# A change to a kernel

A Trainium2 kernel in raw Bass. Each change is traced through the code before it is run; then its result is given, and at the end why.

## The inputs

The reference program's inputs, by name, type and shape:

~~~text
x: float32 [8, 256, 256]
ctx_1024: float32 [8, 256, 256]
mask_BxSxS2_ik1: int32 [8, 256, 256]
L0_xattn_Wq: float32 [256, 256]
L0_xattn_bq: float32 [256]
L0_xattn_Wk: float32 [256, 256]
L0_xattn_bk: float32 [256]
L0_xattn_Wv: float32 [256, 256]
L0_xattn_bv: float32 [256]
L0_xattn_Wo: float32 [256, 256]
L0_xattn_bo: float32 [256]
L0_ffn_router_W: float32 [256, 8]
L0_ffn_router_b: float32 [8]
L0_ffn_W1: float32 [8, 256, 1024]
L0_ffn_b1: float32 [8, 1024]
L0_ffn_W2: float32 [8, 1024, 256]
L0_ffn_b2: float32 [8, 256]
L1_xattn_w_q: float32 [1024, 256]
L1_xattn_w_k: float32 [1024, 256]
L1_xattn_w_v: float32 [1024, 256]
L1_xattn_w_o: float32 [256, 1024]
L1_ffn_gate_w: float32 [8, 256]
L1_ffn_w1: float32 [8, 1024, 256]
L1_ffn_w2: float32 [8, 256, 1024]
L1_ffn_w3: float32 [8, 1024, 256]
L2_ffn_CB: float32 [256, 256]
L2_ffn_SCB: float32 [256]
L2_ffn_bias: float32 [256]
L3_xattn_Wq: float32 [256, 256]
L3_xattn_bq: float32 [256]
L3_xattn_Wk: float32 [256, 256]
L3_xattn_bk: float32 [256]
L3_xattn_Wv: float32 [256, 256]
L3_xattn_bv: float32 [256]
L3_ffn_w1: float32 [1024, 256]
L3_ffn_conv_w: float32 [1024, 1, 3]
L3_ffn_conv_b: float32 [1024]
L3_ffn_w2: float32 [256, 1024]
~~~

## The kernel

This version passes the check below. Parts that the changes do not touch are left out, as marked.

~~~python
from contextlib import ExitStack, contextmanager
import concourse.bass as bass
from concourse import mybir
F32 = mybir.dt.float32
F32R = mybir.dt.float32r
BF16 = mybir.dt.bfloat16
I32 = mybir.dt.int32
U32 = mybir.dt.uint32
ALU = mybir.AluOpType
ACT = mybir.ActivationFunctionType
AX = mybir.AxisListType
P = 128
B, S, D = 8, 256, 256
DK = D // P
TT = B * S // P
TB = S // P
H = 16
# ... lines 18 to 40 left out
def layer_norm(nc, top, tag, x, xt, ident, first=None, router=None):
    SLOTS = 2
    with top.stage() as ctx:
        def sb(name, shape, dt=F32):
            return ctx.enter_context(nc.sbuf_tensor(tag + name, shape, dt))
# ... lines 46 to 54 left out
        block = ctx.enter_context(nc.Block())
# ... lines 56 to 63 left out
        def _(dve):
# ... lines 65 to 70 left out
            dve.tensor_tensor(diff[:, :], stats[:, :, 1], stats[:, :, 4], ALU.subtract).then_inc(comb, 1)
# ... lines 72 to 92 left out
            for b in range(B):
                if b >= SLOTS and not router:
                    dve.wait_ge(transposed, b - SLOTS + 1)
                for t in range(b * TB, (b + 1) * TB):
                    dve.tensor_scalar(xn[:, t if router else t % (SLOTS * TB), :], x[:, t, :], mean[:, t:t + 1],
                                      rstd[:, t:t + 1], ALU.subtract, ALU.mult).then_inc(normed, 1)
        @block.tensor
        def _(pe):
# ... lines 101 to 119 left out
            if router:
                logits(B - 1).then_inc(logits_done, 1)
        @block.scalar
        def _(act):
            act.wait_ge(comb, 6)
            act.activation(root[:, :], vareps[:, :], ACT.Sqrt).then_inc(rooted, 1)
            for b in range(B):
                act.wait_ge(transposed, b + 1)
                act.activation(xt[:, :, b * S:(b + 1) * S], tp[:, b % SLOTS, :, :], ACT.Copy).then_inc(evacuated, 1)
# ... lines 129 to 132 left out
def attention0(nc, top, x, xt, io, consts):
    G, NG, W = 4, H // 4, 32
    U = H // 2
# ... lines 136 to 139 left out
    with top.stage() as ctx:
        def sb(name, shape, dt=F32):
            return ctx.enter_context(nc.sbuf_tensor("a0_" + name, shape, dt))
        wq, wk, wv = (sb(n, [P, DK, D]) for n in ("wq", "wk", "wv"))
# ... lines 144 to 153 left out
        V = sb("V", [P, 2, TB, H, W])
        top_s = sb("top_s", [P, TB, H])
        mpart, mrest = sb("mpart", [H, 3, S], BF16), sb("mrest", [H, S])
        pT = sb("pT", [P, 2, 2, TB, S])
# ... lines 158 to 160 left out
        ps = ctx.enter_context(nc.psum_tensor("a0_ps", [P, 8, 512], F32))
# ... lines 162 to 175 left out
        block = ctx.enter_context(nc.Block())
# ... lines 177 to 189 left out
        def _(sp):
            sp.sem_inc(stacked, 16)
            sp.sem_inc(mrow_landed, 16)
            def load(b, s):
                sp.wait_ge(v_proj, b + 1)
# ... lines 195 to 218 left out
            def feed(b, s):
                sp.wait_ge(pv_done, b * U + 2)
# ... lines 221 to 239 left out
        def _(pe):
            pe.sem_inc(v_proj, 2)
            pe.sem_inc(pv_done, 2)
# ... lines 243 to 245 left out
            def project(b, s, half, left=1):
                pe.wait_ge(ctx_in[s], half * 16 + 16)
                pe.wait_ge(norm_done, left)
                for n, (w, src, done) in enumerate(((wq, xt, q_proj), (wk, ctxT, k_proj))):
# ... lines 250 to 254 left out
                    mm.then_inc(done, 1)
# ... lines 256 to 260 left out
                mm.then_inc(v_proj, 1)
            def scores(b, s, before):
# ... lines 263 to 266 left out
                for u in range(U):
                    if u >= 2:
                        pe.wait_ge(max_done, b * U + (u - 1))
                    elif before is not None:
                        pe.wait_ge(exp_done, before * U + (U - 1 + u))
                    for j in range(2):
                        h, bank = 2 * u + j, ps[:, 2 * (u % 2) + j, :]
# ... lines 274 to 278 left out
                    mm.then_inc(s_ready, 1)
# ... lines 280 to 284 left out
            def weigh(b, s):
                pe.wait_ge(mrow_landed, (b + 1) * 48 + 16)
                pe.wait_ge(v_out, b + 1)
                for u in range(U + 1):
                    if u < U:
                        if u >= 2:
                            pe.wait_ge(exp_done, b * U + (u - 1))
                        else:
                            pe.wait_ge(max_done, b * U + (U - 1 + u))
                        for j in range(2):
                            h, bank = 2 * u + j, ps[:, 2 * (u % 2) + j, :]
# ... lines 296 to 301 left out
                    if u > 0:
                        m = u - 1
                        n, g0 = m // 2, 2 * (m % 2)
                        pe.wait_ge(exp_done, b * U + (m + 1))
# ... lines 306 to 311 left out
                        mm.then_inc(pv_done, 1)
# ... lines 313 to 317 left out
            def output(b):
# ... lines 319 to 324 left out
            def batch(b, s, half, last):
# ... lines 326 to 330 left out
                pe.wait_ge(v_out, b + 1 if last else b + 2)
                pe.wait_ge(lo_done, b * 2 + 2 if last else b * 2 + 4)
# ... lines 333 to 341 left out
        def _(pool):
# ... lines 343 to 350 left out
            def batch(b, s, half, last):
                if not last:
                    pool.wait_ge(pv_done, b * U + 2)
# ... lines 354 to 356 left out
        def _(act):
            act.wait_ge(weights, 16 * 7)
            def split(b, first=False):
# ... lines 360 to 362 left out
                for n, done in enumerate((q_proj, k_proj)):
                    act.wait_ge(done, b + 1)
# ... lines 365 to 368 left out
                for n in range(2):
                    act.wait_ge(rest_done, b * 2 + (n + 1))
                    act.activation(part[:, 1, n, :, :], rest[:, n, :, :], ACT.Copy).then_inc(mid_done, 1)
            def split_maxima(b):
                act.wait_ge(mt_ready, b + 1)
                act.wait_ge(mrow_landed, b * 48 + 16)
                act.mul(mpart[:, 0, :], ps[0:H, 4, 0:S], -1.0).then_inc(mhi_done, 1)
                act.wait_ge(mrest_done, b + 1)
                act.activation(mpart[:, 1, :], mrest[:, :], ACT.Copy).then_inc(mmid_done, 1)
            def batch(b, s, half, last):
                if not last:
                    split(b + 1)
                for u in range(U):
                    act.wait_ge(st_ready, b * U + (u + 1))
                    act.wait_ge(pv_done, b * U + (u + 1))
                    act.activation(pT[:, u % 2, :, :, :].rearrange("p j t n -> p j (t n)"),
                                   ps[:, 2 * (u % 2):2 * (u % 2) + 2, :], ACT.Exp,
                                   scale=float(D0) ** -0.5).then_inc(exp_done, 1)
                if not last:
# ... lines 388 to 392 left out
        def _(dve):
# ... lines 394 to 396 left out
            for s in range(2):
                dve.memset(V[:, s, :, :, :], 0.0).then_inc(ones_set, 1)
# ... lines 399 to 401 left out
            dve.memset(V[:, :, :, :, D0:D0 + 1].rearrange("p s t h w -> p (s t) h w"), 1.0).then_inc(ones_set, 1)
            dve.wait_ge(weights, 16 * 7)
            def prepare(b, s, half):
# ... lines 405 to 408 left out
                for n in range(2):
                    dve.wait_ge(hi_done, b * 2 + (n + 1))
                    for c in range(DK):
                        a = dve.scalar_tensor_tensor(out=rest[:, n, c, :], in0=ps[:, 6 + n, c * S:(c + 1) * S],
                                                     scalar=bqk[:, n, c:c + 1], in1=part[:, 0, n, c, :],
                                                     op0=ALU.add, op1=ALU.subtract)
                    a.then_inc(rest_done, 1)
                for n in range(2):
                    dve.wait_ge(mid_done, b * 2 + (n + 1))
                    dve.tensor_tensor(part[:, 2, n, :, :], rest[:, n, :, :], part[:, 1, n, :, :], ALU.subtract
                                      ).then_inc(lo_done, 1)
                dve.wait_ge(v_proj, b + 3)
                dve.wait_ge(ones_set, 5)
                dve.tensor_tensor(V[:, s, :, :, 0:D0], ps[:, 6, :].rearrange("p (t h w) -> p t h w", t=TB, h=H),
                                  bv[:, :].rearrange("p (h w) -> p h w", h=H).unsqueeze(1).to_broadcast([P, TB, H, D0]),
                                  ALU.add).then_inc(v_out, 1)
            def reciprocals(b):
                dve.wait_ge(sums_landed, b * (16 * G) + 16 * G)
                dve.reciprocal(recip[:, :], sums[:, :]).then_inc(recip_done, 1)
            def maxima(b, before):
                for u in range(U):
                    if u == 3 and before is not None:
                        reciprocals(before)
                    dve.wait_ge(s_ready, b * U + (u + 1))
                    dve.tensor_reduce(top_s[:, :, 2 * u:2 * u + 2].rearrange("p t j -> p j t"),
                                      ps[:, 2 * (u % 2):2 * (u % 2) + 2, :].rearrange("p j (t k) -> p j t k", t=TB),
                                      AX.X, ALU.max).then_inc(max_done, 1)
            def split_maxima(b):
                dve.wait_ge(mhi_done, b + 1)
                dve.scalar_tensor_tensor(out=mrest[:, :], in0=ps[0:H, 4, 0:S], scalar=-1.0, in1=mpart[:, 0, :],
                                         op0=ALU.mult, op1=ALU.subtract).then_inc(mrest_done, 1)
                dve.wait_ge(mmid_done, b + 1)
                dve.tensor_tensor(mpart[:, 2, :], mrest[:, :], mpart[:, 1, :], ALU.subtract).then_inc(mlo_done, 1)
            def batch(b, s, half, last):
                if not last:
                    dve.wait_ge(pv_done, b * U + 2)
                    prepare(b + 1, 1 - s, half)
                for c in range(2):
                    dve.wait_ge(pv_done, b * U + (4 * c + 6))
                    dve.wait_ge(l_ready, b * 2 + 1)
                    dve.tensor_copy(oraw[:, 2 * c:2 * c + 2, :].rearrange("p a n -> p (a n)"), ps[:, 4 + c, :]
                                    ).then_inc(o_out, 1)
                if last:
                    reciprocals(b)
                else:
                    maxima(b + 1, b)
                for c in range(2):
                    dve.wait_ge(l_ready, b * 2 + (c + 2))
                    dve.wait_ge(wo_ready, b + 1)
                    dve.tensor_tensor(onorm[:, 2 * c:2 * c + 2, :].rearrange("p a n -> p (a n)"),
                                      oraw[:, 2 * c:2 * c + 2, :].rearrange("p a n -> p (a n)"), ps[:, 6 + c, :],
                                      ALU.mult).then_inc(norm_done, 1)
                if not last:
                    split_maxima(b + 1)
                dve.wait_ge(wo_ready, b + 2)
                xs = x[:, bass.ds(b * TB, TB), :]
                dve.tensor_tensor(xs, ps[:, 5, :].rearrange("p (t d) -> p t d", t=TB), xs, ALU.add
                                  ).then_inc(resid_done, 1)
            prepare(0, 0, 0)
            maxima(0, None)
            split_maxima(0)
            every_batch(dve, batch)
# ... lines 471 to 479 stand in the diff
        high = [sb("w%s_high" % n, [P, DK, H * W], F32R) for n in "qkv"] + [sb("wo_high", [P, U, D], F32R)]
        low = [sb("w%s_low" % n, [P, DK, H * W], F32R) for n in "qkv"] + [sb("wo_low", [P, U, D], F32R)]
# ... lines 482 to 489 stand in the diff
        prob, pT = (work[:, i * 4 * TRI:(i + 1) * 4 * TRI].rearrange("p (s i n) -> p s i n", s=2, i=2)
                    for i in range(2))
        in_V = V[:, :, :, :].rearrange("p t h w -> p (t h w)")
        raw = [r.rearrange("p (a n) -> p a n", a=w.shape[1])
# ... lines 494 to 507 stand in the diff
        block = ctx.enter_context(nc.Block())
        def every_step(engine, step):
            for n in range(OUT):
                step(0, n)
            with engine.Fori(0, B // 2 - 1) as pair:
                for n in range(OUT, OUT + 2 * U):
                    step(pair, n)
            for n in range(OUT + (B - 2) * U, OUT + B * U):
                step(0, n)
        def is_unit(n):
            return 0 <= n < B * U
        def upto(pair, n, each=1, of=1):
            return pair * (2 * U // of * each) + (n + 1) * each
        @block.sync
        def _(sp):
# ... lines 523 to 525 left out
            for n, (name, w_in, before) in enumerate((("a1_wq", wq_in, None), ("a1_wk", wk_in, None),
                                                      ("a1_wv", wv_in, wq_split), ("a1_wo", wo_in, wk_split))):
                if before is not None:
                    sp.wait_ge(before, 1)
                sp.dma_start(raw[n], io[name].rearrange("k p n -> p k n")).then_inc(w_in, 16)
                if n < 2:
                    load(n, n)
            with sp.Fori(0, B // 2 - 1) as pair:
                for s in range(2):
                    sp.wait_ge(src_split, pair * 4 + (2 * s + 2))
                    load(pair * 2 + (2 + s), s)
        @block.tensor
        def _(pe):
            pe.sem_inc(wo_ready, 12)
            def three(out, left, right, start=True, stop=True):
                todo = [(a, b, c) for a, b in PASSES for c in range(len(left[0]))]
                for i, (a, b, c) in enumerate(todo):
                    mm = pe.matmul(out, left[a][c], right[b][c], start=start and i == 0,
                                   stop=stop and i == len(todo) - 1)
# ... lines 545 to 559 stand in the diff
                pe.wait_ge(o_low, upto(pair, m // U * U + c0 + 1))
                if m == 0:
                    pe.wait_ge(wo_split, 1)
                if m % U == 0:
                    pe.wait_ge(resid_done, 1 + upto(pair, m // U - 1, 1, U))
                for c in (c0, c0 + 1):
                    mm = three(ps[:, OB, t * S:(t + 1) * S],
                               [[a[:, m // U % 2 * U + c, t * P:(t + 1) * P]] for a in o], [[w[:, c, :]] for w in wo],
                               start=(c == 0), stop=(c == U - 1))
                mm.then_inc(wo_ready, 1)
# ... lines 570 to 578 stand in the diff
                                          consts["ident"][:, :])
# ... lines 580 to 596 stand in the diff
                if u % U == 0:
                    pe.wait_ge(src_split, upto(pair, u // U, 2, U))
# ... lines 599 to 625 stand in the diff
        @block.scalar
        def _(act):
            def split(pair, b):
# ... lines 629 to 635 stand in the diff
            split(0, 0)
            for n, (w_in, done) in ((1, (wk_in, wk_high)), (2, (wv_in, wv_high)), (3, (wo_in, wo_high))):
                act.wait_ge(w_in, 16)
                act.activation(high[n][:, :, :], raw[n], ACT.Copy).then_inc(done, 1)
            def turned(pair, u):
                act.wait_ge(t_ready, upto(pair, u))
                if u >= 2:
                    act.wait_ge(pv_done, upto(pair, u - 2))
                act.activation(pT[:, u % 2, 0, :], ps[:, TB_, 0:TRI], ACT.Copy).then_inc(t_out0, 1)
            def exps(pair, u):
                s = u % 2
                act.wait_ge(s_ready, upto(pair, u))
                act.wait_ge(bias_done, upto(pair, u))
                if u == 0:
                    act.wait_ge(wo_split, 1)
                if u >= 2:
                    act.wait_ge(t_ready, upto(pair, u - 2))
                    act.wait_ge(recip_done, upto(pair, u - 2))
# ... lines 654 to 689 stand in the diff
                    split(pair, (n + 6) // U)
            every_step(act, step)
# ... lines 692 to 700 stand in the diff
            dve.tensor_tensor(low[0][:, :, :], raw[0], high[0][:, :, :], ALU.subtract).then_inc(wq_split, 1)
            dve.wait_ge(wk_high, 1)
            dve.tensor_tensor(low[1][:, :, :], raw[1], high[1][:, :, :], ALU.subtract).then_inc(wk_split, 1)
            dve.wait_ge(wv_high, 1)
            dve.tensor_tensor(low[2][:, :, :], raw[2], high[2][:, :, :], ALU.subtract).then_inc(wv_split, 1)
            def out_parts(pair, u):
# ... lines 707 to 715 stand in the diff
                dve.tensor_tensor(xs, ps[:, OB, :].rearrange("p (t d) -> p t d", t=TB), xs, ALU.add
                                  ).then_inc(resid_done, 1)
            def turned(pair, u):
                dve.wait_ge(t_ready, upto(pair, u))
                if u >= 2:
                    dve.wait_ge(pv_done, upto(pair, u - 2))
                dve.tensor_copy(pT[:, u % 2, 1, :], ps[:, TB_ + 1, 0:TRI]).then_inc(t_out1, 1)
            def maxima(pair, u):
                s = u % 2
                dve.wait_ge(s_ready, upto(pair, u))
                if u >= 2:
# ... lines 727 to 743 stand in the diff
                if u >= 2:
                    dve.wait_ge(shares_done, upto(pair, u - 2, TB))
# ... lines 746 to 768 stand in the diff
                    parts(pair, n)
            every_step(dve, step)
        @block.gpsimd
        def _(pool):
            def split(pair, b):
                s = b % 2
                pool.wait_ge(src_high, upto(pair, b, 2, U))
                pool.tensor_tensor(src[:, s, 1, 1, :, :], ctx_raw[:, s, :, :], src[:, s, 1, 0, :, :], ALU.subtract
                                   ).then_inc(src_split, 1)
                pool.tensor_tensor(src[:, s, 0, 1, :, :], xt[:, :, bass.ds(pair * (2 * S) + b * S, S)],
                                   src[:, s, 0, 0, :, :], ALU.subtract).then_inc(src_split, 1)
            def shares(pair, u):
                s = u % 2
                pool.wait_ge(recip_done, upto(pair, u))
                for t in range(TB):
                    part = prob[:, s, :, t * P:(P if t == 0 else TRI)]
                    pool.tensor_tensor(part, part, recip[:, s, t, :].unsqueeze(2).to_broadcast([P, 2, P * (t + 1)]),
# ... lines 786 to 793 stand in the diff
                    pool.wait_ge(wo_high, 1)
                    pool.tensor_tensor(low[3][:, :, :], raw[3], high[3][:, :, :], ALU.subtract).then_inc(wo_split, 1)
            every_step(pool, step)
def chained(engine, sem):
    count = [0]
    def step(ins):
        count[0] += 1
        ins.then_inc(sem, 1)
        engine.wait_ge(sem, count[0])
    return step
def gates0(nc, top, logits, hot, weight, consts):
    with top.stage() as ctx:
        def sb(name, shape, dt=F32):
            return ctx.enter_context(nc.sbuf_tensor("g0_" + name, shape, dt))
        bias, rank = consts["rb0"], consts["rank"]
# ... lines 809 to 811 left out
        block = ctx.enter_context(nc.Block())
        def over_e(a):
            return a[:, :].unsqueeze(2).to_broadcast([P, TT, E])
        def over_t(a):
            return a[:, :].unsqueeze(1).to_broadcast([P, TT, E])
        @block.scalar
        def _(act):
            act.wait_ge(shifted, 1)
            act.activation(ex[:, :, :], lb[:, :, :], ACT.Exp).then_inc(exped, 1)
        @block.vector
        def _(dve):
            step = chained(dve, chain)
            step(dve.tensor_tensor(lb[:, :, :], logits[:, :, :], over_t(bias), ALU.add))
            step(dve.tensor_reduce(m[:, :], lb[:, :, :], AX.X, ALU.max))
            dve.tensor_tensor(lb[:, :, :], lb[:, :, :], over_e(m), ALU.subtract).then_inc(shifted, 1)
            dve.wait_ge(exped, 1)
            step(dve.tensor_reduce(s[:, :], ex[:, :, :], AX.X, ALU.add))
            step(dve.reciprocal(r[:, :], s[:, :]))
            step(dve.tensor_tensor(pr[:, :, :], ex[:, :, :], over_e(r), ALU.mult))
            step(dve.tensor_reduce(weight[:, :], pr[:, :, :], AX.X, ALU.max))
            step(dve.tensor_tensor(eq[:, :, :], pr[:, :, :], over_e(weight), ALU.is_equal))
            step(dve.tensor_tensor(eq[:, :, :], eq[:, :, :], over_t(rank), ALU.mult))
            step(dve.tensor_reduce(s[:, :], eq[:, :, :], AX.X, ALU.max))
            step(dve.tensor_tensor(hot[:, :, :], eq[:, :, :], over_e(s), ALU.is_equal))
def over_experts(a):
    return a[:, :].unsqueeze(2).to_broadcast([P, TT, E])
def gates1(nc, top, logits, hot1, hot2, m1, m2, consts):
    with top.stage() as ctx:
# ... lines 840 to 842 left out
        block = ctx.enter_context(nc.Block())
        @block.vector
        def _(dve):
            step = chained(dve, chain)
            def first_hot(out, values, largest):
                step(dve.tensor_tensor(out[:, :, :], values[:, :, :], over_experts(largest), ALU.is_equal))
                step(dve.tensor_tensor(out[:, :, :], out[:, :, :],
                                       consts["rank"][:, :].unsqueeze(1).to_broadcast([P, TT, E]), ALU.mult))
                step(dve.tensor_reduce(s[:, :], out[:, :, :], AX.X, ALU.max))
                step(dve.tensor_tensor(out[:, :, :], out[:, :, :], over_experts(s), ALU.is_equal))
            step(dve.tensor_reduce(m1[:, :], logits[:, :, :], AX.X, ALU.max))
# ... lines 854 to 856 left out
            step(dve.tensor_reduce(m2[:, :], rest[:, :, :], AX.X, ALU.max))
            first_hot(hot2, rest, m2)
def shares1(nc, top, logits, hot1, m1, m2, r1, r2, ctx):
    def sb(name):
        return ctx.enter_context(nc.sbuf_tensor("s1_" + name, [P, TT, E], F32))
# ... lines 862 to 864 left out
    def scalar_work(act):
        act.wait_ge(shifted, 1)
        act.activation(ex1[:, :, :], t1[:, :, :], ACT.Exp).then_inc(exped, 1)
        act.activation(ex2[:, :, :], t2[:, :, :], ACT.Exp).then_inc(exped, 1)
    def vector_work(dve):
        step = chained(dve, chain)
        def share(r, m, ex, dropped):
            step(dve.tensor_tensor(keep[:, :, :], ab[:, :, :], over_experts(m), ALU.max))
            step(dve.tensor_scalar(keep[:, :, :], keep[:, :, :], 0.02, None, ALU.mult))
            step(dve.tensor_tensor(rest[:, :, :], over_experts(m), logits[:, :, :], ALU.subtract))
            step(dve.tensor_tensor(keep[:, :, :], rest[:, :, :], keep[:, :, :], ALU.is_le))
            if dropped is not None:
                step(dve.tensor_tensor(rest[:, :, :], keep[:, :, :], dropped[:, :, :], ALU.mult))
                step(dve.tensor_tensor(keep[:, :, :], keep[:, :, :], rest[:, :, :], ALU.subtract))
            step(dve.tensor_tensor(keep[:, :, :], keep[:, :, :], ex[:, :, :], ALU.mult))
            step(dve.tensor_reduce(s[:, :], keep[:, :, :], AX.X, ALU.add))
            step(dve.reciprocal(r[:, :], s[:, :]))
        step(dve.tensor_tensor(t1[:, :, :], logits[:, :, :], over_experts(m1), ALU.subtract))
# ... lines 883 to 890 left out
def dispatch(nc, top, tag, xn, hots, dest, table, NT, xs, consts, meanwhile=None):
    with top.stage() as ctx:
        def sb(name, shape, dt=F32):
            return ctx.enter_context(nc.sbuf_tensor(tag + name, shape, dt))
# ... lines 895 to 907 left out
        block = ctx.enter_context(nc.Block())
# ... lines 909 to 974 left out
def expert_tiles(nc, top, tag, xs, ys, table, NT, io, consts, gated):
# ... lines 976 to 978 left out
    with top.stage() as ctx:
        def sb(name, shape, dt=F32):
            return ctx.enter_context(nc.sbuf_tensor(tag + name, shape, dt))
# ... lines 982 to 992 left out
        py = ctx.enter_context(nc.psum_tensor(tag + "py", [P, 2, 512], F32))
# ... lines 994 to 998 left out
        block = ctx.enter_context(nc.Block())
# ... lines 1000 to 1013 left out
        def _(sp):
# ... lines 1015 to 1017 left out
            def load(i, s, half):
                sp.wait_ge(turned, i + 1)
                sp.dma_start(xg[:, s, :], xs[bass.ds(i * P, P), :]).then_inc(x_ready[s], 16)
                sp.wait_ge(turned, i + 2)
# ... lines 1022 to 1036 left out
        def _(pe):
            pe.sem_inc(turned, 2)
            pe.sem_inc(y_ready, 2)
            def turn(i, s, half):
# ... lines 1041 to 1044 left out
                mm.then_inc(turned, 1)
# ... lines 1046 to 1069 left out
        def _(act):
# ... lines 1071 to 1074 left out
            def turn_out(i, s, half):
                act.wait_ge(turned, i + 3)
# ... lines 1077 to 1139 left out
        block = ctx.enter_context(nc.Block())
# ... lines 1141 to 1158 left out
def linear_attention(nc, top, x, xt, io):
    with top.stage() as ctx:
        def sb(name, shape, dt=F32):
            return ctx.enter_context(nc.sbuf_tensor("a2_" + name, shape, dt))
# ... lines 1163 to 1168 left out
        block = ctx.enter_context(nc.Block())
        @block.sync
        def _(sp):
            with sp.Fori(0, B // 2) as pair:
                for s, sem in enumerate((loaded0, loaded1)):
# ... lines 1174 to 1183 left out
        def _(pe):
            pe.sem_inc(o_ready, 2)
            pe.sem_inc(kv_ready, 2)
            with pe.Fori(0, B // 2) as pair:
                for s, sem in enumerate((loaded0, loaded1)):
# ... lines 1189 to 1222 left out
def scaled_linear(nc, top, x, xt, io):
    with top.stage() as ctx:
        def sb(name, shape, dt=F32):
            return ctx.enter_context(nc.sbuf_tensor("f2_" + name, shape, dt))
# ... lines 1227 to 1233 left out
        block = ctx.enter_context(nc.Block())
# ... lines 1235 to 1260 left out
        def _(dve):
# ... lines 1262 to 1267 left out
            with dve.Fori(0, B // 2) as pair:
                for s in range(2):
# ... lines 1270 to 1272 left out
                    dve.tensor_tensor(o1[:, s, :, :], po[:, s, :, :],
                                      scale[:, :].unsqueeze(1).to_broadcast([P, TB, D]), ALU.mult).then_inc(o1_done, 1)
                    dve.wait_ge(o1_done, b + 3)
                    dve.wait_ge(resid_done, b + 1)
                    dve.tensor_tensor(o2[:, s, :, :], o1[:, s, :, :],
                                      bias[:, :].unsqueeze(1).to_broadcast([P, TB, D]), ALU.add).then_inc(o2_done, 1)
# ... lines 1279 to 1281 left out
def attention3(nc, top, x, xt, io, consts):
    with top.stage() as ctx:
        def sb(name, shape, dt=F32):
            return ctx.enter_context(nc.sbuf_tensor("a3_" + name, shape, dt))
        wq, wk, wv = (sb(n, [P, DK, D]) for n in ("wq", "wk", "wv"))
# ... lines 1287 to 1290 left out
        V = sb("V", [P, TB, D])
        top_s, shift, l, rl = (sb(n, [P, TB]) for n in ("top_s", "shift", "l", "rl"))
        pr, pT = sb("pr", [P, TB, S]), sb("pT", [P, TB, S])
        bank = [ctx.enter_context(nc.psum_tensor(f"a3_{n}", [P, 2, S], F32)) for n in ("q", "k", "v", "s", "t", "o")]
# ... lines 1295 to 1300 left out
        block = ctx.enter_context(nc.Block())
        @block.sync
        def _(sp):
# ... lines 1304 to 1307 left out
            with sp.Fori(0, B) as b:
                sp.wait_ge(v_proj, b + 1)
# ... lines 1310 to 1316 left out
        def _(pe):
            pe.sem_inc(v_proj, 1)
            pe.wait_ge(weights, 16 * 6)
            def queries_keys(b):
# ... lines 1321 to 1324 left out
                mm.then_inc(q_proj, 1)
# ... lines 1326 to 1330 left out
                mm.then_inc(k_proj, 1)
            def values(b):
                pe.wait_ge(v_out, b + 1)
# ... lines 1334 to 1337 left out
                mm.then_inc(v_proj, 1)
            def batch(b, last):
                pe.wait_ge(q_out, 2 * b + 2)
                pe.wait_ge(k_out, 2 * b + 2)
                pe.wait_ge(exp_done, 2 * b + 1)
# ... lines 1343 to 1346 left out
                mm.then_inc(s_ready, 1)
                if not last:
                    queries_keys(b + 1)
                pe.wait_ge(exp_done, 2 * b + 3)
                pe.wait_ge(t_out, b + 1)
# ... lines 1352 to 1358 left out
                pe.wait_ge(t_out, b + 2)
                pe.wait_ge(v_out, b + 2)
# ... lines 1361 to 1370 left out
        def _(act):
            act.sem_inc(exp_done, 1)
            act.wait_ge(weights, 16 * 6)
            def queries(b):
                act.wait_ge(q_proj, b + 1)
                for n in range(DK):
                    act.activation(qT[:, n, :], pq[:, n, :], ACT.Identity, bias=bq[:, n:n + 1]).then_inc(q_out, 1)
            def batch(b, last):
                act.wait_ge(shift_done, b + 1)
                act.wait_ge(l_done, b + 1)
                for q in range(TB):
                    act.activation(pr[:, q, :], pS[:, q, :], ACT.Exp, bias=shift[:, q:q + 1],
                                   scale=float(D) ** -0.5, accum_out=l[:, q:q + 1]).then_inc(exp_done, 1)
# ... lines 1384 to 1388 left out
        def _(dve):
            for sem in (v_out, t_out, resid_done, o_ready, l_done):
                dve.sem_inc(sem, 1)
            dve.wait_ge(weights, 16 * 6)
            def keys(b):
                dve.wait_ge(k_proj, b + 1)
                for n in range(DK):
                    dve.tensor_scalar(kT[:, n, :], pk[:, n, :], bk[:, n:n + 1], None, ALU.add).then_inc(k_out, 1)
            def values(b):
                dve.wait_ge(v_proj, b + 2)
                dve.wait_ge(o_ready, b + 1)
                dve.tensor_tensor(V[:, :, :], pv[:, :, :], bv[:, :].unsqueeze(1).to_broadcast([P, TB, D]), ALU.add
                                  ).then_inc(v_out, 1)
            def batch(b, last):
                dve.wait_ge(s_ready, b + 1)
                dve.tensor_reduce(top_s[:, :], pS[:, :, :], AX.X, ALU.max).then_inc(max_done, 1)
                dve.wait_ge(max_done, b + 1)
                dve.tensor_scalar(shift[:, :], top_s[:, :], -float(D) ** -0.5, None, ALU.mult).then_inc(shift_done, 1)
# ... lines 1407 to 1410 left out
                dve.tensor_copy(pT[:, :, :], pt[:, :, :]).then_inc(t_out, 1)
                dve.wait_ge(exp_done, 2 * b + 3)
# ... lines 1413 to 1424 left out
def bit_ffn(nc, top, x, ident, io, consts, out):
    BANKS = 3
    with top.stage() as ctx:
        def sb(name, shape, dt=F32):
            return ctx.enter_context(nc.sbuf_tensor("f3_" + name, shape, dt))
# ... lines 1430 to 1459 left out
        block = ctx.enter_context(nc.Block())
# ... lines 1461 to 1470 left out
        def upto(pair, i, of=1):
            return pair * (2 * of) + (i + 1)
        @block.sync
        def _(sp):
# ... lines 1475 to 1484 left out
            sp.wait_ge(stored, 16 * B)
        @block.vector
        def _(dve):
            dve.memset(magic[:, :], MAGIC).then_inc(magic_set, 1)
            for i, part in enumerate((xh, xl)):
                for end in (0, S + 1):
                    dve.tensor_scalar(part[:, :, :, end:end + 1],
                                      consts["ones"][:, 0:2 * DK].rearrange("p (s k) -> p s k", k=DK).unsqueeze(3),
                                      0.0, None, ALU.mult).then_inc(pads_set, 1)
# ... lines 1494 to 1523 left out
            def norm(pair, b, t):
# ... lines 1525 to 1527 left out
                dve.tensor_scalar(xn[:, t, :], x[:, row, :], mean[:, bass.ds(row, 1)], rstd[:, bass.ds(row, 1)],
                                  ALU.subtract, ALU.mult).then_inc(xn_done, 1)
# ... lines 1530 to 1594 left out
            def step(pair, n):
                new, turn, hid, end, last = (is_batch(n - i) for i in range(5))
# ... lines 1597 to 1615 left out
        def _(act):
# ... lines 1617 to 1629 left out
            def high_part(pair, b):
# ... lines 1631 to 1633 left out
                act.activation(xh[:, b % 2, :, 1:S + 1], px[:, :, :], ACT.Copy).then_inc(x_high, 1)
# ... lines 1635 to 1649 left out
            def turned_back(pair, b, t):
# ... lines 1651 to 1654 left out
                act.activation(sqT[:, t, :, :], pb[:, :, :], ACT.Copy).then_inc(sqT_out, 1)
            def step(pair, n):
                new, turn, hid, end, last = (is_batch(n - i) for i in range(5))
# ... lines 1658 to 1694 left out
        def _(pe):
            pe.wait_ge(asum_done, 2)
            pe.matmul(po[:, 0:2], consts["ones"][:, :], asum[:, :], start=True, stop=True).then_inc(sum_ready, 1)
# ... lines 1698 to 1705 left out
            def hidden(pair, b, f):
                if f == 0:
                    pe.wait_ge(x_low, upto(pair, b))
                    if b == 0:
                        pe.wait_ge(w1_ready, 1)
                        pe.wait_ge(pads_set, 4)
# ... lines 1712 to 1745 left out
            def step(pair, n):
                new, turn, hid, end, last = (is_batch(n - i) for i in range(5))
# ... lines 1748 to 1763 left out
def build(nc, io, out, sublayers=8, first=0):
    with ExitStack() as top:
        def sb(name, shape, dt=F32):
            return top.enter_context(nc.sbuf_tensor(name, shape, dt))
# ... lines 1768 to 1776 left out
        ident, identb = sb("ident", [P, P]), sb("identb", [P, P], BF16)
# ... lines 1778 to 1780 left out
        trif, tri = sb("trif", [P, 2, P]), sb("tri", [P, 2, P], BF16)
# ... lines 1782 to 1784 left out
        consts = {"ident": ident, "identb": identb, "ones": ones, "tri": tri, "zeros": zeros, "thr": thr,
                  "index": index, "rank": rank, "below": below, "rb0": rb0}
        with nc.Block() as block:
            @block.sync
            def _(sp):
                sp.dma_start(ident[:, :], io["ident"]).then_inc(consts_loaded, 16)
                sp.dma_start(trif[:, :, :], io["tri"].rearrange("t p n -> p t n")).then_inc(consts_loaded, 16)
# ... lines 1792 to 1801 left out
            def _(dve):
# ... lines 1803 to 1805 left out
                dve.tensor_copy(identb[:, :], ident[:, :]).then_inc(consts_made, 1)
                dve.tensor_scalar(tri[:, :, :], trif[:, :, :], NEG, None, ALU.mult).then_inc(consts_made, 1)
# ... lines 1808 to 1905 left out
~~~

## The check

Each version is built for the chip and then run in the instruction-level simulator with its race detector on. The run must end, and the outputs must be finite and agree with the reference within bounds. A version can fail by a data race, a semaphore race, a deadlock, NaN or inf, wrong values, a read of memory that it has not written, or a refusal by the build. The simulator fills memory that was never written with NaN and refuses most reads of bytes that still belong to an earlier tile.

## Change 1, to the kernel above

~~~diff
--- before.py
+++ after.py
@@ -471,9 +471,9 @@
 def attention1(nc, top, x, xt, io, consts):
     U, W = H // 2, D1
     TRI = S + P
-    SCORE, TURN, VALUE, OUT = 2, 4, 5, 10
+    SCORE, SHARE, TURN, VALUE, OUT = 2, 3, 4, 5, 10
     PASSES = ((0, 0), (1, 0), (0, 1))
-    QB, KB, SB, TB_, VB, OB = 0, 1, 2, 4, 6, 7
+    QK, OB, SB, TB_ = 0, 1, 2, 6
     with top.stage() as ctx:
         def sb(name, shape, dt=F32):
             return ctx.enter_context(nc.sbuf_tensor("a1_" + name, shape, dt))
@@ -482,8 +482,7 @@
         wq, wk, wv, wo = ((h[:, :, :], l[:, :, :]) for h, l in zip(high, low))
         ctx_raw = sb("ctx_raw", [P, 2, DK, S])
         src = sb("src", [P, 2, 2, 2, DK, S], F32R)
-        q = sb("q", [P, 2, 2, 2, S], F32R)
-        k = sb("k", [P, 2, 2, S], F32R)
+        qk = sb("qk", [P, 2, 2, 2, S], F32R)
         V = sb("V", [P, TB, H, W])
         work = sb("work", [P, 2 * 2 * 2 * TRI])
         top_s, bias, total, recip = (sb(n, [P, 2, TB, 2]) for n in ("top_s", "bias", "total", "recip"))
@@ -494,14 +493,15 @@
                for r, w in zip((in_V, work[:, 0:DK * H * W]) * 2, high)]
         o = [sb("o_" + n, [P, 2 * U, S], F32R) for n in ("high", "low")]
         ps = ctx.enter_context(nc.psum_tensor("a1_ps", [P, 8, 512], F32))
+        o_ps = ps[:, TB_:TB_ + 2, TRI:TRI + P]
         (wq_in, wk_in, wv_in, wo_in, wq_high, wk_high, wv_high, wo_high, wq_split, wk_split, wv_split, wo_split,
-         pads_set, ctx_in0, ctx_in1, src_high, src_split, q_proj, k_proj, v_proj, q_high, k_high, q_low, k_low,
+         ctx_in0, ctx_in1, src_high, src_split, qk_proj, v_proj, qk_high, qk_low,
          v_out, s_ready, max_done, bias_done, exp_done, recip_done, shares_done, t_ready, t_out0, t_out1, pv_done,
          o_high, o_low, wo_ready, resid_done) = (
              top.semaphore("a1_" + n) for n in (
                  "wq_in", "wk_in", "wv_in", "wo_in", "wq_high", "wk_high", "wv_high", "wo_high", "wq_split",
-                 "wk_split", "wv_split", "wo_split", "pads_set", "ctx_in0", "ctx_in1", "src_high", "src_split",
-                 "q_proj", "k_proj", "v_proj", "q_high", "k_high", "q_low", "k_low", "v_out", "s_ready",
+                 "wk_split", "wv_split", "wo_split", "ctx_in0", "ctx_in1", "src_high", "src_split",
+                 "qk_proj", "v_proj", "qk_high", "qk_low", "v_out", "s_ready",
                  "max_done", "bias_done", "exp_done", "recip_done", "shares_done", "t_ready", "t_out0", "t_out1",
                  "pv_done", "o_high", "o_low", "wo_ready", "resid_done"))
         ctx_in = (ctx_in0, ctx_in1)
@@ -545,15 +545,15 @@
                 return mm
             def values(pair, u):
                 h, s = u % U * 2, u % 2
-                pe.wait_ge(t_out0, upto(pair, u))
-                pe.wait_ge(t_out1, upto(pair, u))
+                last = B * U - 1
+                for t_out in (t_out0, t_out1):
+                    pe.wait_ge(t_out, upto(pair, min(u + 1, last)))
                 pe.wait_ge(v_out, upto(pair, u // 4, 2, 4))
-                if u >= 1:
-                    pe.wait_ge(o_low, upto(pair, u - 1))
-                for c in range(TB):
+                for c, block in ((0, 0), (0, 1), (1, 1)):
                     for i in range(2):
-                        mm = pe.matmul(ps[i * W:(i + 1) * W, VB, c * P:S], V[:, c, h + i, :],
-                                       pT[:, s, i, c * S:(S if c == 0 else TRI)], start=(c == 0), stop=(c == TB - 1))
+                        mm = pe.matmul(o_ps[i * W:(i + 1) * W, block, :], V[:, c, h + i, :],
+                                       pT[:, s, i, (c + block) * P:(c + block + 1) * P],
+                                       start=(c == 0), stop=(c == block))
                 mm.then_inc(pv_done, 1)
             def output(pair, m):
                 t, c0 = m // 4 % TB, m % 4 * 2
@@ -570,9 +570,8 @@
             def turn(pair, u):
                 s = u % 2
                 pe.wait_ge(shares_done, upto(pair, u, TB))
-                if u >= 1:
-                    pe.wait_ge(t_out0, upto(pair, u - 1))
-                    pe.wait_ge(t_out1, upto(pair, u - 1))
+                if u >= 2:
+                    pe.wait_ge(o_low, upto(pair, u - 2))
                 for i in range(2):
                     for n in range(3):
                         mm = pe.transpose(ps[:, TB_ + i, n * P:(n + 1) * P], prob[:, s, i, n * P:(n + 1) * P],
@@ -580,17 +579,23 @@
                 mm.then_inc(t_ready, 1)
             def scores(pair, u):
                 s = u % 2
-                pe.wait_ge(q_low, upto(pair, u, 2))
-                pe.wait_ge(k_low, upto(pair, u))
-                if u >= 1:
-                    pe.wait_ge(exp_done, upto(pair, u - 1, 4))
+                if u >= 2:
+                    pe.wait_ge(exp_done, upto(pair, u - 2, 4))
+                if u % 4 == 0:
+                    pe.wait_ge(v_out, upto(pair, u // 4, 2, 4))
                 for i in range(2):
                     for t in range(TB):
-                        three(ps[:, SB + i, t * S:(t + 1) * S], [[q[:, s, i, a, t * P:(t + 1) * P]] for a in range(2)],
-                              [[k[:, s, a, :]] for a in range(2)], stop=False)
                         diagonal = t * (S + P)
-                        mm = pe.matmul(ps[:, SB + i, diagonal:diagonal + P], consts["identb"][:, :],
-                                       consts["tri"][:, 0, :], start=False, stop=True)
+                        pe.matmul(ps[:, SB + 2 * s + i, diagonal:diagonal + P], consts["identb"][:, :],
+                                  consts["tri"][:, 0, :], start=(t == 0), stop=False, skip_group_check=True)
+                pe.wait_ge(qk_low, upto(pair, u))
+                for t in range(TB):
+                    for n, (a, b) in enumerate(PASSES):
+                        for i in range(2):
+                            r = slice(i * W, (i + 1) * W)
+                            mm = pe.matmul(ps[:, SB + 2 * s + i, t * S:(t + 1) * S],
+                                           qk[r, s, a, 0, t * P:(t + 1) * P], qk[r, s, b, 1, :], start=False, stop=(n == len(PASSES) - 1),
+                                           skip_group_check=True)
                 mm.then_inc(s_ready, 1)
             def project(pair, u):
                 slot, c0 = u // U % 2, u % U
@@ -599,27 +604,27 @@
                 if u == 0:
                     pe.wait_ge(wq_split, 1)
                     pe.wait_ge(wk_split, 1)
-                elif u % 4 == 1:
-                    pe.wait_ge(v_out, upto(pair, u // 4, 2, 4))
                 else:
-                    pe.wait_ge(q_low, upto(pair, u - 1, 2))
-                    pe.wait_ge(k_low, upto(pair, u - 1))
-                for bank, w, which, done in ((QB, wq, 0, q_proj), (KB, wk, 1, k_proj)):
-                    three(ps[:, bank, 0:S], [[a[:, c, c0 * P:(c0 + 1) * P] for c in range(DK)] for a in w],
-                          [[src[:, slot, which, a, c, :] for c in range(DK)] for a in range(2)]).then_inc(done, 1)
+                    pe.wait_ge(qk_low, upto(pair, u - 1))
+                for which, w in enumerate((wq, wk)):
+                    mm = three(ps[:, QK, which * S:(which + 1) * S],
+                               [[a[:, c, c0 * P:(c0 + 1) * P] for c in range(DK)] for a in w],
+                               [[src[:, slot, which, a, c, :] for c in range(DK)] for a in range(2)])
+                mm.then_inc(qk_proj, 1)
             def project_values(pair, u):
                 slot, half = u // U % 2, u // 4 % 2
-                pe.wait_ge(q_low, upto(pair, u - 1, 2))
-                pe.wait_ge(k_low, upto(pair, u - 1))
+                if u >= 3:
+                    pe.wait_ge(exp_done, upto(pair, u - 3, 4))
                 if u == 1:
                     pe.wait_ge(wv_split, 1)
                 for t in range(TB):
-                    three(ps[:, t, :],
+                    three(ps[:, SB + t, :],
                           [[src[:, slot, 1, a, c, t * P:(t + 1) * P] for c in range(DK)] for a in range(2)],
                           [[w[:, c, half * 512:(half + 1) * 512] for c in range(DK)] for w in wv]
                           ).then_inc(v_proj, 1)
             def step(pair, n):
-                for behind, work in ((VALUE, values), (TURN, turn), (SCORE, scores), (0, project_values), (OUT, output), (0, project)):
+                for behind, work in ((TURN, turn), (SCORE, scores), (0, project_values), (VALUE, values), (OUT, output),
+                                     (0, project)):
                     if is_unit(n - behind) and (work is not project_values or n % 4 == 1):
                         work(pair, n - behind)
             every_step(pe, step)
@@ -629,7 +634,7 @@
                 s = b % 2
                 act.wait_ge(ctx_in[s], pair * 16 + (b // 2 + 1) * 16)
                 if b >= 2:
-                    act.wait_ge(k_proj, upto(pair, (b - 1) * U - 1))
+                    act.wait_ge(qk_proj, upto(pair, (b - 1) * U - 1))
                 act.activation(src[:, s, 1, 0, :, :], ctx_raw[:, s, :, :], ACT.Copy).then_inc(src_high, 1)
                 act.activation(src[:, s, 0, 0, :, :], xt[:, :, bass.ds(pair * (2 * S) + b * S, S)], ACT.Copy
                                ).then_inc(src_high, 1)
@@ -654,36 +659,31 @@
                 for i in range(2):
                     for t in range(TB):
                         act.activation(prob[:, s, i, t * P:(P if t == 0 else TRI)],
-                                       ps[:, SB + i, t * S:(t * S + P * (t + 1))], ACT.Exp,
+                                       ps[:, SB + 2 * s + i, t * S:(t * S + P * (t + 1))], ACT.Exp,
                                        bias=bias[:, s, t, i:i + 1], scale=float(D1) ** -0.5,
                                        accum_out=total[:, s, t, i:i + 1]).then_inc(exp_done, 1)
             def value_half(pair, u):
                 act.wait_ge(v_proj, pair * (8 * 1) + (u // 4 * 2 + 1))
                 if u == 1:
                     act.wait_ge(wv_split, 1)
-                if u >= 5:
-                    act.wait_ge(pv_done, upto(pair, u - 5 - (u % 4 - 1)))
+                if u >= 9:
+                    act.wait_ge(pv_done, upto(pair, u - 6))
                 act.activation(V[:, 0, 8 * (u // 4 % 2):8 * (u // 4 % 2) + 8, :],
-                               ps[:, 0, :].rearrange("p (h w) -> p h w", w=W), ACT.Copy).then_inc(v_out, 1)
+                               ps[:, SB, :].rearrange("p (h w) -> p h w", w=W), ACT.Copy).then_inc(v_out, 1)
             def parts(pair, u):
                 s = u % 2
-                act.wait_ge(q_proj, upto(pair, u))
-                if u == 0:
-                    act.wait_ge(pads_set, 1)
+                act.wait_ge(qk_proj, upto(pair, u))
                 if u >= 2:
                     act.wait_ge(s_ready, upto(pair, u - 2))
-                for i in range(2):
-                    r = slice(i * W, (i + 1) * W)
-                    act.activation(q[r, s, i, 0, :], ps[r, QB, 0:S], ACT.Copy).then_inc(q_high, 1)
-                act.wait_ge(k_proj, upto(pair, u))
-                act.activation(k[:, s, 0, :], ps[:, KB, 0:S], ACT.Copy).then_inc(k_high, 1)
+                act.activation(qk[:, s, 0, :, :].rearrange("p a n -> p (a n)"), ps[:, QK, :], ACT.Copy
+                               ).then_inc(qk_high, 1)
             def step(pair, n):
                 if is_unit(n - TURN):
                     turned(pair, n - TURN)
+                if is_unit(n - SCORE):
+                    exps(pair, n - SCORE)
                 if is_unit(n) and n % 4 == 1:
                     value_half(pair, n)
-                if is_unit(n - SCORE):
-                    exps(pair, n - SCORE)
                 if is_unit(n):
                     parts(pair, n)
                 if n % U == 2 and is_unit(n + 6):
@@ -692,9 +692,6 @@
         @block.vector
         def _(dve):
             dve.sem_inc(resid_done, 1)
-            dve.tensor_scalar(q[:, :, :, :, :].rearrange("p s i a (t n) -> p (s i a t) n", n=P),
-                              consts["ident"][:, :].unsqueeze(1).to_broadcast([P, 8 * TB, P]), 0.0, None, ALU.mult
-                              ).then_inc(pads_set, 1)
             dve.wait_ge(wq_in, 16)
             dve.tensor_copy(high[0][:, :, :], raw[0]).then_inc(wq_high, 1)
             dve.wait_ge(wq_high, 1)
@@ -707,9 +704,10 @@
                 s, before = u % (2 * U), u - 2 * U
                 dve.wait_ge(pv_done, upto(pair, u))
                 dve.wait_ge(wo_ready, 12 + upto(pair, before // U * U + 4 + before % U // 2))
-                dve.tensor_copy(o[0][:, s, :], ps[:, VB, 0:S]).then_inc(o_high, 1)
+                dve.tensor_copy(o[0][:, s, :].rearrange("p (t n) -> p t n", n=P), o_ps).then_inc(o_high, 1)
                 dve.wait_ge(o_high, upto(pair, u))
-                dve.tensor_tensor(o[1][:, s, :], ps[:, VB, 0:S], o[0][:, s, :], ALU.subtract).then_inc(o_low, 1)
+                dve.tensor_tensor(o[1][:, s, :].rearrange("p (t n) -> p t n", n=P), o_ps,
+                                  o[0][:, s, :].rearrange("p (t n) -> p t n", n=P), ALU.subtract).then_inc(o_low, 1)
             def residual(pair, u):
                 dve.wait_ge(wo_ready, 12 + upto(pair, u))
                 xs = x[:, bass.ds(pair * (2 * TB) + u // U * TB, TB), :]
@@ -727,17 +725,17 @@
                     dve.wait_ge(bias_done, upto(pair, u - 2))
                     dve.wait_ge(exp_done, upto(pair, u - 2, 4))
                 for t in range(TB):
-                    dve.tensor_reduce(top_s[:, s, t, :], ps[:, SB:SB + 2, t * S:t * S + P * (t + 1)], AX.X, ALU.max
+                    dve.tensor_reduce(top_s[:, s, t, :], ps[:, SB + 2 * s:SB + 2 * s + 2, t * S:t * S + P * (t + 1)], AX.X, ALU.max
                                       ).then_inc(max_done, 1)
                 dve.wait_ge(max_done, upto(pair, u, 2))
                 dve.tensor_scalar(bias[:, s, :, :], top_s[:, s, :, :], -float(D1) ** -0.5, None, ALU.mult
                                   ).then_inc(bias_done, 1)
             def value_half(pair, u):
                 dve.wait_ge(v_proj, upto(pair, u // 4, 2, 4))
-                if u >= 5:
-                    dve.wait_ge(pv_done, upto(pair, u - 5 - (u % 4 - 1)))
+                if u >= 9:
+                    dve.wait_ge(pv_done, upto(pair, u - 6))
                 dve.tensor_copy(V[:, 1, 8 * (u // 4 % 2):8 * (u // 4 % 2) + 8, :],
-                                ps[:, 1, :].rearrange("p (h w) -> p h w", w=W)).then_inc(v_out, 1)
+                                ps[:, SB + 1, :].rearrange("p (h w) -> p h w", w=W)).then_inc(v_out, 1)
             def reciprocals(pair, u):
                 s = u % 2
                 dve.wait_ge(exp_done, upto(pair, u, 4))
@@ -746,23 +744,20 @@
                 dve.reciprocal(recip[:, s, :, :], total[:, s, :, :]).then_inc(recip_done, 1)
             def parts(pair, u):
                 s = u % 2
-                dve.wait_ge(q_high, upto(pair, u, 2))
-                for i in range(2):
-                    r = slice(i * W, (i + 1) * W)
-                    dve.tensor_tensor(q[r, s, i, 1, :], ps[r, QB, 0:S], q[r, s, i, 0, :], ALU.subtract
-                                      ).then_inc(q_low, 1)
-                dve.wait_ge(k_high, upto(pair, u))
-                dve.tensor_tensor(k[:, s, 1, :], ps[:, KB, 0:S], k[:, s, 0, :], ALU.subtract).then_inc(k_low, 1)
+                dve.wait_ge(qk_high, upto(pair, u))
+                dve.tensor_tensor(qk[:, s, 1, :, :].rearrange("p a n -> p (a n)"), ps[:, QK, :],
+                                  qk[:, s, 0, :, :].rearrange("p a n -> p (a n)"), ALU.subtract).then_inc(qk_low, 1)
             def step(pair, n):
+                if is_unit(n - TURN):
+                    turned(pair, n - TURN)
+                if is_unit(n - SHARE):
+                    reciprocals(pair, n - SHARE)
+                if is_unit(n - SCORE):
+                    maxima(pair, n - SCORE)
                 if is_unit(n - VALUE):
                     out_parts(pair, n - VALUE)
-                if is_unit(n - TURN):
-                    turned(pair, n - TURN)
                 if is_unit(n) and n % 4 == 1:
                     value_half(pair, n)
-                if is_unit(n - SCORE):
-                    maxima(pair, n - SCORE)
-                    reciprocals(pair, n - SCORE)
                 if is_unit(n - OUT) and (n - OUT) % U == U - 1:
                     residual(pair, n - OUT)
                 if is_unit(n):
@@ -786,8 +781,8 @@
                                        ALU.mult).then_inc(shares_done, 1)
             split(0, 0)
             def step(pair, n):
-                if is_unit(n - SCORE):
-                    shares(pair, n - SCORE)
+                if is_unit(n - SHARE):
+                    shares(pair, n - SHARE)
                 if n % U == 2 and is_unit(n + 6):
                     split(pair, (n + 6) // U)
                 if n == 1:
~~~

### Trace

1. Diff, in order.
- Constants: SHARE=3 is new. Banks become QK=0, OB=1, SB=2 (2..5 by unit parity), TB_=6,7.
- Buffers: `q`, `k` merge into `qk` [P,2,2,2,S]. `o_ps` = banks 6 and 7, columns 384..511.
- Semaphores: `pads_set` and separate q/k ones go; `qk_proj`, `qk_high`, `qk_low` arrive.
- PE `values`: writes `o_ps`, waits `t_out` for `min(u + 1, last)`, loses its `o_low(u - 1)` wait.
- PE `turn`: loses `t_out0/1(u - 1)`, gains `o_low(u - 2)` for u >= 2.
- PE `scores`: mask first, then 64-row products, banks 2+2s+i; waits moved.
- PE `project`, `project_values`: bank 0 and banks 2,3; waits changed; step order changed.
- ACT: `split`, `exps`, `value_half`, `parts`, step order.
- DVE: pad writing gone; `out_parts`, `maxima`, `value_half`, `parts`, step order.
- Pool: `shares` one step later.

2. Counts. B=8, U=8, so units are 0..63 and `last` = 63. `every_step` runs n=0..9, then the loop body n=10..25 for 3 pairs, then n=58..73. TRI=384, so transposes fill columns 0..383 of banks 6,7 and `o_ps` the remaining 128. Columns are disjoint, but the banks are shared. The Trainium skill's PSUM page says that two engines in one bank and quadrant at once collide even at disjoint columns, so each such pair needs an order.

3. Bank 0. `project(u)` waits `qk_low(u-1)`; DVE's low part waited `qk_high`, so both readers are finished. ACT overwrites `qk[:, s]` only after `s_ready(u-2)`. For n=0, u=0 there is no earlier reader. New `qk` is written whole by ACT and DVE before `scores` waits `qk_low(u)`, so the removed zero pad is not read: the rows are sliced by head.

4. Score banks. Unit u uses banks 2,3 (even) or 4,5 (odd), and `scores(u)` waits `exp_done(u-2)`. `start=(t == 0)` clears the whole bank's bits; the t=1 mask at column 384 finds clear bits and overwrites; later products add on masked columns, and on the others the first overwrites and the rest add. That gives scores plus mask. The two 64-row groups go to different banks. Values projection at n=5 uses banks 2,3: it waits `exp_done(2)`, and `scores(4)` at n=6 waits `v_out` >= 4, closing both sides.

5. V reuse. Unit 9 rewrites heads 0..7, last used by unit 3: `pv_done(9-6)`. Unit 13 waits for unit 7. Unit 5 writes heads 8..15, not used earlier. These counts match.

6. Cycles? At step n PE's `values(n-5)` needs `turned(n-4)`, the first act of ACT's and DVE's step n; those need `turn(n-4)`, earlier on PE, and `pv_done(n-6)`, from PE's step n-1. `turn(n-4)` needs `shares(n-4)`, Pool's step n-1, and `o_low(n-6)`, DVE's step n-1. Printed waits show no cycle.

7. Transpose banks, middle trip. `turn(10)` waits `o_low(8)`. `values(8)` had waited `t_out0/1(9)`, so `o_low(8)` also implies the reads of unit 9's transposes. `values(9)` follows `turn(10)` on PE, and waits `t_out(10)`; `o_low(8)` covers the old `o_ps`. The steady state closes.

8. First trips. `turn(0)` at n=4 has no predecessor. At n=5 `turn(1)` runs before `values(0)`. `if u >= 2` skips the new wait, and the old `t_out(0)` waits are gone. What orders `turn(1)`'s write of bank 6 after ACT's `turned(0)` read of it? The one wait left is `shares_done(1)`. Its chain is Pool `shares(1)` <- `recip_done(1)` (DVE step 4) <- `exp_done(1)` (ACT step 3). ACT's `turned(0)` sits in ACT step 4, after those exps, so it is not in that chain. On DVE `turned(0)` does precede `reciprocals(1)` in queue order, which touches bank 7 only.

9. Other PE waits between the two transposes: `scores(2)` at n=4 waits `exp_done(0)`, `v_out` is not asked for (2 % 4 != 0), and `qk_low(2)`; `project(4)` waits `qk_low(3)`, from DVE's step 3 `parts(3)`, behind ACT's step 3 `parts(3)`. None includes `t_out0(0)`. So PE's rewrite of columns 0..383 of bank 6 and ACT's `ps[:, TB_, 0:TRI]` read are unordered.

10. Last trips. `values(62)` at n=67, `values(63)` at n=68. There is no `turn(64)` to carry `o_low(62)`. `values(63)` waits `t_out` for `min(64, 63)` = 63, already met by `values(62)`, and `v_out`, long met. Between them is only `output(57)`: c0=2, so `o_low` >= 60, unit 59. DVE step 67 runs `turned(63)` and then `out_parts(62)`, which starts on `pv_done(62)`. PE may write `o_ps` for unit 63 while DVE reads unit 62's values, the same columns of banks 6 and 7. The removed `o_low(u - 1)` wait is what held this.

11. Operands: `o_ps` reads carry one PSUM input per DVE instruction, F32R outputs in SBUF; nothing there looks refused. Score slices start at partitions 0 and 64, legal row tiles.

12. Weighing. Layout, deadlock and accumulation close. Two pairs of accesses have no order: `turn(1)` against ACT's `turned(0)`, met first, and `values(63)` against DVE's `out_parts(62)`, where the overlap in time is likely because `pv_done(62)` releases the reader just as PE goes on. The race detector is expected to report the pair in bank 6 or 7 before any comparison of values.

Verdict before the run: it fails with a data race (chance of passing: 4 in 100).

### Result

The version failed with a data race.

~~~text
PsumBankConflict: PSUM bank conflict (core 0): PE WRITE(a1_ps) and the earlier Activation READ(a1_ps) both use PSUM bank 6, partitions 0-31, and nothing orders them: the earlier instruction is Activation instruction #316 and engine PE is only synchronized with Activation instructions through #315.
Prior Instruction I-6067 : ACT Activation wait:S[a1_t_ready]>=1 out=[dt.float32@a1_work_set+1536:[[3072, 128], [1, 384]]] in=[dt.float32@a1_ps_set+3072:[[4096, 128], [1, 384]], 0, 1, 0] func=ActivationFunctionType.Copy  update:S[a1_t_out0]++1
Current Instruction I-4140 :  PE Matmult wait:S[a1_shares_done]>=4 out=[dt.float32@a1_ps_set+3072:[[4096, 128], [1, 128]]] in=[dt.float32@ident_set:[[128, 128], [1, 128]], dt.float32@a1_work_set+768:[[3072, 128], [1, 128]]] start_tensor_calc=True stop_tensor_calc=True is_transpose=True tile_size=(128, 128) tile_position=(0, 0) 
~~~

## Trying a fix

Steps 8 and 9 found it: `a1_t_ready]>=1` marks `turned(0)`, Activation #316, reading bank 6; `a1_shares_done]>=4` marks `turn(1)`, and PE knows only #315. A repair must supply that order, and the `o_low(62)` order that step 10 found missing for `values(63)`.

~~~diff
--- before.py
+++ after.py
@@ -549,4 +549,6 @@
                 for t_out in (t_out0, t_out1):
                     pe.wait_ge(t_out, upto(pair, min(u + 1, last)))
+                if u == last:
+                    pe.wait_ge(o_low, upto(pair, u - 1))
                 pe.wait_ge(v_out, upto(pair, u // 4, 2, 4))
                 for c, block in ((0, 0), (0, 1), (1, 1)):
@@ -571,4 +573,7 @@
                 s = u % 2
                 pe.wait_ge(shares_done, upto(pair, u, TB))
+                if u == 1:
+                    pe.wait_ge(t_out0, upto(pair, u - 1))
+                    pe.wait_ge(t_out1, upto(pair, u - 1))
                 if u >= 2:
                     pe.wait_ge(o_low, upto(pair, u - 2))
~~~

`turn(1)` now waits for both count-1 copies, which need only `turn(0)`. `values(63)` waits for `o_low` 63, which `out_parts(62)` gives after `pv_done(62)`; neither wait closes a cycle. Units 1 and 63 occur only outside the loop body, so the counts are plain. From `turn(2)` on, `o_low(u - 2)` carries the order. The remaining risk is a fault hidden in the reordered score banks or in the 64-row products. Chance of passing: 87 in 100.

The patched version passed the check.

The pass shows that the check finds no unordered pair in the patched version; it was not run on a chip. The patch cures the fault and adds waits only at units 1 and 63. No run tested a hunk alone: the first message reached only bank 6 at `turn(1)`, so the `o_low(62)` wait rests on the code. By step 8, DVE's queue order already puts `turned(0)` before `reciprocals(1)`, so the `t_out1` wait may add nothing.

## Why change 1 failed

The rule that decides the case is that two engines in one PSUM bank and quadrant need an order; it comes from the message and the Trainium skill's PSUM page. Before the change, `turn` waited for `t_out0` and `t_out1` of unit u - 1 for every u >= 1, and `values` for `o_low` of u - 1. That page measured colliding reads returning wrong data, so on a chip results could be wrong where accesses overlap.

The trace in hindsight. The verdict before the run was right. Step 8 decided it, by asking what `turn(1)` still waits for once `if u >= 2` skips the new wait; step 9 excluded the other PE waits.

The first run settles only that pair. Step 10's second fault was not reached by it, but the code supports it: `min(64, 63)` is 63, already waited for by `values(62)`, and `output(57)` waits `o_low` >= 60, which is unit 59. The patched version closes it with the `if u == last` wait, so its pass does not show whether the detector would have reported that pair.

To carry over. When a wait on the previous unit is replaced by one on an older unit under `if u >= 2`, check the unit the guard skips and the last unit whose index is clamped for what still orders each PSUM bank's reader before its next writer.
